# Attention pipeline rework: full-height masked-key score matmuls, two alternating score banks, split key/query semaphores, and the output stages moved one step earlier

A Trainium2 kernel in raw Bass, reviewed for correctness before it was run.

## The reference

~~~python
import numpy as np
import jax
import jax.numpy as jnp
def _softmax(x, axis=-1):
    return jax.nn.softmax(x, axis=axis)
def _gelu(x):
    return jax.nn.gelu(x, approximate=True)
def _silu(x):
    return jax.nn.silu(x)
def _sigmoid(x):
    return jax.nn.sigmoid(x)
def _layernorm(x, axis=-1, eps=1e-05):
    m = jnp.mean(x, axis=axis, keepdims=True)
    v = jnp.var(x, axis=axis, keepdims=True)
    return (x - m) / jnp.sqrt(v + eps)
def _scatter_add(tgt, idx, src, axis=0):
    return tgt.at[idx].add(src)
def _segment_sum(src, seg, n):
    return jax.ops.segment_sum(src, seg, n)
kernel_name = 'mk_rec_standalone_d1_rec_r8_6da5a6'
def setup_inputs(seed: int=0):
    np.random.seed(seed)
    _w = jnp.asarray
    def _rec_inputs():
        import jax
        import jax.numpy as jnp
        _rk = jax.random.key(seed)
        r_x = -0.000125008 + 0.999885 * jax.random.normal(jax.random.fold_in(_rk, 1), (512, 64, 128), jnp.float32)
        return r_x
    r_x = _rec_inputs()
    def _L0_rec_setup():
        import jax, jax.numpy as jnp
        import numpy as np
        B, N, D = (512, 64, 128)
        H, ATT = (8, 32)
        SCALE = ATT ** (-0.5)
        key = jax.random.key(seed)
        k1, k2, k3, k4, k5 = jax.random.split(key, 5)
        x = jax.random.normal(k1, (B, N, D), dtype=jnp.float32)
        W_Q = jax.random.normal(k2, (H, D, ATT), dtype=jnp.float32) * (2.0 / (D + ATT)) ** 0.5
        W_K = jax.random.normal(k3, (H, D, ATT), dtype=jnp.float32) * (2.0 / (D + ATT)) ** 0.5
        W_V = jax.random.normal(k4, (H, D, ATT), dtype=jnp.float32) * (2.0 / (D + ATT)) ** 0.5
        W_res = jax.random.normal(k5, (D, H * ATT), dtype=jnp.float32) * (2.0 / (D + H * ATT)) ** 0.5
        return {'x': x, 'W_Q': W_Q, 'W_K': W_K, 'W_V': W_V, 'W_res': W_res}
    _L0_rec_all = _L0_rec_setup()
    _L0_rec_in = {k: v for k, v in _L0_rec_all.items() if k in ('W_Q', 'W_K', 'W_V', 'W_res')}
    del _L0_rec_all
    return {'r_x': r_x, 'L0_rec_W_Q': _L0_rec_in['W_Q'], 'L0_rec_W_K': _L0_rec_in['W_K'], 'L0_rec_W_V': _L0_rec_in['W_V'], 'L0_rec_W_res': _L0_rec_in['W_res']}
def reference(r_x, L0_rec_W_Q, L0_rec_W_K, L0_rec_W_V, L0_rec_W_res):
    import jax
    import jax.numpy as jnp
    def _L0_rec_ref(x, W_Q, W_K, W_V, W_res):
        import jax, jax.numpy as jnp
        import numpy as np
        B, N, D = (512, 64, 128)
        H, ATT = (8, 32)
        SCALE = ATT ** (-0.5)
        Q = jnp.einsum('bnd,hdk->bhnk', x, W_Q)
        K = jnp.einsum('bnd,hdk->bhnk', x, W_K)
        V = jnp.einsum('bnd,hdk->bhnk', x, W_V)
        scores = jnp.einsum('bhnk,bhmk->bhnm', Q, K) * SCALE
        attn = jax.nn.softmax(scores, axis=-1)
        ctx = jnp.einsum('bhnm,bhmk->bhnk', attn, V)
        ctx = ctx.transpose(0, 2, 1, 3).reshape(x.shape[0], x.shape[1], H * ATT)
        res = x @ W_res
        return jax.nn.relu(ctx + res)
    y = _L0_rec_ref(r_x, L0_rec_W_Q, L0_rec_W_K, L0_rec_W_V, L0_rec_W_res)
    return y
_drawn_inputs = setup_inputs
def setup_inputs(seed=0):
    import zlib
    import numpy as np
    out = dict(_drawn_inputs(seed))
    spreads = {}
    factors = {}
    for name, (base, spread) in spreads.items():
        noise = np.random.default_rng([zlib.crc32(name.encode()), seed]).standard_normal(out[name].shape)
        drawn = base * np.exp(spread * noise) if base else spread * noise
        out[name] = jnp.asarray(drawn.astype(out[name].dtype))
    for name, factor in factors.items():
        out[name] = (out[name] * factor).astype(out[name].dtype)
    return out
~~~

## The kernel before

This version passed the check below.

~~~python
import concourse.bass as bass
from concourse import mybir
from contextlib import ExitStack
def build_attention_program(nc: bass.Bass, x_t: bass.AP, w_t: bass.AP, out: bass.AP):
    fp32 = mybir.dt.float32
    fp32r = mybir.dt.float32r
    ALU = mybir.AluOpType
    ACT = mybir.ActivationFunctionType
    AX = mybir.AxisListType
    D, TOKENS = x_t.shape
    F = out.shape[1]
    N, ATT = 64, 32
    H = F // ATT
    HP = H // 2
    SCALE = float(ATT) ** -0.5
    TILE = 128
    TB = TILE // N
    PAIR = 2 * TILE
    GT = 4
    GROUP = GT * TILE
    GROUPS = TOKENS // GROUP
    TILES = TOKENS // TILE
    CHUNKS = F // 128
    BODY = 2 * GT
    TURNS = TILES // BODY - 2
    LAST_STEP = TILES + 2
    ctx = ExitStack()
    with ctx:
        def sb(name, shape, dt=fp32):
            return ctx.enter_context(nc.sbuf_tensor(name, shape, dt))
        def bank(name):
            return ctx.enter_context(nc.psum_tensor(name, [128, 512], fp32))
        def sem(name):
            return ctx.enter_context(nc.semaphore(name))
        w_in = sb("w_in", [128, 4 * F])
        w_hi = sb("w_hi", [128, 4 * F], fp32r)
        w_lo = sb("w_lo", [128, 4 * F], fp32r)
        x_in = [sb(f"x_in{i}", [128, GROUP]) for i in range(2)]
        x_hi = [sb(f"x_hi{i}", [128, PAIR], fp32r) for i in range(4)]
        x_lo = [sb(f"x_lo{i}", [128, PAIR], fp32r) for i in range(4)]
        qT = [sb(f"qT{i}", [128, CHUNKS, PAIR]) for i in range(2)]
        kT = [sb(f"kT{i}", [128, CHUNKS, 2, PAIR]) for i in range(2)]
        probs = [sb(f"probs{i}", [128, 2, H // 2, N]) for i in range(2)]
        row_max = [sb(f"row_max{i}", [128, 2, H // 2]) for i in range(2)]
        probs_t = sb("probs_t", [128, HP, TILE])
        v_blocks = [sb(f"v_blocks{i}", [128, TB, HP, 2, ATT + 1]) for i in range(2)]
        inv_sum = sb("inv_sum", [128, H])
        head_out = sb("head_out", [128, H, ATT])
        out_sb = [sb(f"out_sb{i}", [128, GT, F]) for i in range(2)]
        identity = sb("identity", [128, 128])
        parity = sb("parity", [128, 2])
        key_bank = bank("key_bank")
        query_bank = bank("query_bank")
        score_banks = ctx.enter_context(nc.psum_tensor("score_banks", [128, 2, 512], fp32))
        probs_t_bank = bank("probs_t_bank")
        v_bank = bank("v_bank")
        ctx_bank = bank("ctx_bank")
        res_bank = bank("res_bank")
        key_psum = key_bank[:, :].rearrange("p (c n) -> p c n", c=CHUNKS)
        query_psum = query_bank[:, :].rearrange("p (c n) -> p c n", c=CHUNKS)
        score = score_banks[:, :, 0:H // 2 * N].rearrange("p r (q m) -> p r q m", m=N)
        ctx_psum = ctx_bank[:, 0:H * (ATT + 1)].rearrange("p (h e) -> p h e", h=H)
        w_loaded = [sem(f"w_loaded{i}") for i in range(2)]
        x_loaded = [sem(f"x_loaded{i}") for i in range(2)]
        stored = [sem(f"stored{i}") for i in range(2)]
        pool_steps = sem("pool_steps")
        constants = sem("constants")
        w_rounded = sem("w_rounded")
        w_split = sem("w_split")
        x_rounded = sem("x_rounded")
        x_split = sem("x_split")
        qk_projected = sem("qk_projected")
        qk_copied = sem("qk_copied")
        scores_begun = sem("scores_begun")
        scored = sem("scored")
        maxed = sem("maxed")
        scores_shifted = sem("scores_shifted")
        exped = sem("exped")
        transposed = sem("transposed")
        probs_t_copied = sem("probs_t_copied")
        v_projected = sem("v_projected")
        v_copied = sem("v_copied")
        res_projected = sem("res_projected")
        attended = sem("attended")
        inverted = sem("inverted")
        scaled = sem("scaled")
        res_added = sem("res_added")
        finished = sem("finished")
        block = ctx.enter_context(nc.Block())
        def tile(turn, s):
            return turn * BODY + s
        def pair(turn, s):
            return turn * (BODY // 2) + s // 2
        def real(turn, s):
            return not isinstance(turn, int) or 0 <= tile(turn, s) < TILES
        def reaches(count, least):
            return not isinstance(count, int) or count >= least
        def run_steps(eng, step):
            for t in range(BODY):
                step(0, t)
            with eng.Fori(1, TURNS + 1) as turn:
                for s in range(BODY):
                    step(turn, s)
            for t in range((TURNS + 1) * BODY, LAST_STEP + 1):
                step(TURNS + 1, t - (TURNS + 1) * BODY)
        @block.sync
        def _(sp):
            def load(g, i):
                sp.dma_start(x_in[i][:, :], x_t[:, bass.ds(g * GROUP, GROUP)]).then_inc(x_loaded[i], 16)
            def store(g, i):
                sp.wait_ge(finished, g * GT + GT)
                rows = out[bass.ds(g * GROUP, GROUP), :].rearrange("(t p) f -> p t f", p=TILE)
                sp.dma_start(rows, out_sb[i][:, :, :]).then_inc(stored[i], 16)
            sp.dma_start(w_in[:, 0:2 * F], w_t[:, 0:2 * F]).then_inc(w_loaded[0], 16)
            load(0, 0)
            sp.dma_start(w_in[:, 2 * F:], w_t[:, 2 * F:]).then_inc(w_loaded[1], 16)
            load(1, 1)
            with sp.Fori(0, GROUPS // 2 - 1) as turn:
                for i in range(2):
                    sp.wait_ge(x_split, turn * 4 + (2 * i + 2))
                    load(turn * 2 + (i + 2), i)
                    store(turn * 2 + i, i)
            for i in range(2):
                store(GROUPS - 2 + i, i)
            for i in range(2):
                sp.wait_ge(stored[i], 16 * (GROUPS // 2))
        @block.gpsimd
        def _(pool):
            count = 0
            def in_turn(instruction):
                nonlocal count
                count += 1
                instruction.then_inc(pool_steps, 1)
                pool.wait_ge(pool_steps, count)
            in_turn(nc.gpsimd.memset(identity[:, :], 0.0))
            in_turn(nc.gpsimd.memset(parity[:, :], 0.0))
            for i in range(2):
                in_turn(nc.gpsimd.memset(v_blocks[i][:, :, :, :, :], 0.0))
            in_turn(nc.gpsimd.affine_select(out=identity[:, :], in_=identity[:, :], compare_op=ALU.not_equal,
                                            fill=1.0, base=0, pattern=[[-1, 128]], channel_multiplier=1))
            for q in range(4):
                in_turn(nc.gpsimd.memset(parity[32 * q:32 * q + 32, q % 2:q % 2 + 1], 1.0))
            for i in range(2):
                for j in range(2):
                    last = nc.gpsimd.memset(v_blocks[i][64 * j:64 * j + 64, :, :, j, ATT:ATT + 1], 1.0)
                    if (i, j) != (1, 1):
                        in_turn(last)
            last.then_inc(constants, 1)
        @block.tensor
        def _(pe):
            def three_products(psum, w_cols, s, x_cols, x_stationary):
                hi, lo = x_hi[s // 2 % 4], x_lo[s // 2 % 4]
                for n, (w, x) in enumerate(((w_lo, hi), (w_hi, lo), (w_hi, hi))):
                    stationary, moving = w[:, w_cols], x[:, x_cols]
                    if x_stationary:
                        stationary, moving = moving, stationary
                    last = nc.tensor.matmul(psum, stationary, moving, start=(n == 0), stop=(n == 2))
                return last
            def project_qk(turn, s, is_q):
                k = pair(turn, s) * 2 + is_q
                pe.wait_ge(x_split, pair(turn, s) + 1)
                if reaches(pair(turn, s), 1):
                    pe.wait_ge(qk_copied, k - 1)
                for c in range(CHUNKS):
                    col = (1 - is_q) * F + c * 128
                    last = three_products((query_psum if is_q else key_psum)[:, c, :], slice(col, col + 128),
                                          s, slice(0, PAIR), False)
                last.then_inc(qk_projected, 1)
            def scores(turn, s):
                i, u, t = s // 2 % 2, s % 2, tile(turn, s)
                if u == 0:
                    pe.wait_ge(qk_copied, pair(turn, s) * 2 + 2)
                if reaches(t, 1):
                    pe.wait_ge(scores_shifted, t)
                pe.sem_inc(scores_begun, 1)
                for c in range(CHUNKS):
                    for b in range(TB):
                        tok = slice(u * TILE + b * N, u * TILE + b * N + N)
                        for r in range(2):
                            rows = slice(64 * r, 64 * r + 64)
                            last = nc.tensor.matmul(
                                score[64 * b:64 * b + 64, r, 2 * c:2 * c + 2, :],
                                qT[i][rows, c, tok], kT[i][rows, c, :, tok], start=True, stop=True)
                last.then_inc(scored, 1)
            def transposes(turn, s):
                pe.wait_ge(exped, tile(turn, s) + 1)
                for hp in range(HP):
                    c, r = hp // 2, hp % 2
                    last = nc.tensor.transpose(probs_t_bank[:, 128 * hp:128 * hp + 128],
                                               probs[s % 2][:, r, 2 * c:2 * c + 2, :].rearrange("p j m -> p (j m)"),
                                               identity[:, :])
                last.then_inc(transposed, 1)
            def project_v(turn, s):
                t, u = tile(turn, s), s % 2
                if reaches(t, 1):
                    pe.wait_ge(v_copied, t)
                three_products(v_bank[:, 0:F], slice(2 * F, 3 * F), s, slice(u * TILE, u * TILE + TILE),
                               True).then_inc(v_projected, 1)
            def project_res(turn, s):
                t, u = tile(turn, s), s % 2
                if reaches(t, 1):
                    pe.wait_ge(res_added, t)
                three_products(res_bank[:, 0:F], slice(3 * F, 4 * F), s, slice(u * TILE, u * TILE + TILE),
                               True).then_inc(res_projected, 1)
            def attend(turn, s):
                t = tile(turn, s)
                if reaches(t, 1):
                    pe.wait_ge(scaled, t)
                pe.wait_ge(v_copied, t + 1)
                pe.wait_ge(probs_t_copied, t + 1)
                for hp in range(HP):
                    for b in range(TB):
                        last = nc.tensor.matmul(
                            ctx_psum[64 * b:64 * b + 64, 2 * hp:2 * hp + 2, :],
                            probs_t[:, hp, 64 * b:64 * b + 64], v_blocks[s % 2][:, b, hp, :, :],
                            start=True, stop=True)
                last.then_inc(attended, 1)
            def step(turn, s):
                if real(turn, s - 2):
                    transposes(turn, s - 2)
                if real(turn, s):
                    scores(turn, s)
                if real(turn, s + 2):
                    project_qk(turn, s + 2, s % 2)
                if real(turn, s - 1):
                    project_v(turn, s - 1)
                if real(turn, s - 2):
                    project_res(turn, s - 2)
                    attend(turn, s - 2)
            pe.wait_ge(w_split, 1)
            project_qk(0, 0, 0)
            project_qk(0, 0, 1)
            pe.wait_ge(w_split, 2)
            pe.wait_ge(constants, 1)
            run_steps(pe, step)
        @block.scalar
        def _(act):
            def copy_qk(turn, s, is_q):
                q, i = pair(turn, s), s // 2 % 2
                act.wait_ge(qk_projected, q * 2 + (is_q + 1))
                if not is_q and reaches(q, 2):
                    act.wait_ge(scored, q * 2 - 2)
                if is_q:
                    last = nc.scalar.activation(qT[i][:, :, :], query_psum, ACT.Copy)
                else:
                    for j in range(2):
                        last = nc.scalar.activation(kT[i][:, :, j, :], key_psum, ACT.Copy, scale=parity[:, j:j + 1])
                last.then_inc(qk_copied, 1)
            def copy_probs_t(turn, s):
                act.wait_ge(transposed, tile(turn, s) + 1)
                nc.scalar.activation(probs_t[:, :, :], probs_t_bank[:, :].rearrange("p (c n) -> p c n", c=HP),
                                     ACT.Copy).then_inc(probs_t_copied, 1)
            def copy_v(turn, s):
                t = tile(turn, s)
                act.wait_ge(v_projected, t + 1)
                if reaches(t, 2):
                    act.wait_ge(attended, t - 1)
                for b in range(TB):
                    v = v_bank[64 * b:64 * b + 64, 0:F].rearrange("p (c j k) -> p j c k", c=HP, j=2)
                    for j in range(2):
                        last = nc.scalar.activation(v_blocks[s % 2][64 * j:64 * j + 64, b, :, j, 0:ATT],
                                                    v[:, j, :, :], ACT.Copy)
                last.then_inc(v_copied, 1)
            def exp(turn, s):
                act.wait_ge(scores_shifted, tile(turn, s) + 1)
                nc.scalar.activation(probs[s % 2][:, :, :, :], probs[s % 2][:, :, :, :], ACT.Exp,
                                     scale=SCALE).then_inc(exped, 1)
            def step(turn, s):
                if real(turn, s - 2):
                    copy_probs_t(turn, s - 2)
                if real(turn, s + 2):
                    copy_qk(turn, s + 2, s % 2)
                if real(turn, s - 1):
                    copy_v(turn, s - 1)
                if real(turn, s):
                    exp(turn, s)
            act.wait_ge(constants, 1)
            copy_qk(0, 0, 0)
            copy_qk(0, 0, 1)
            run_steps(act, step)
        @block.vector
        def _(dve):
            def split_w(half):
                cols = slice(half * 2 * F, (half + 1) * 2 * F)
                dve.wait_ge(w_loaded[half], 16)
                nc.vector.tensor_copy(w_hi[:, cols], w_in[:, cols]).then_inc(w_rounded, 1)
                dve.wait_ge(w_rounded, half + 1)
                nc.vector.tensor_tensor(w_lo[:, cols], w_in[:, cols], w_hi[:, cols].bitcast(fp32),
                                        ALU.subtract).then_inc(w_split, 1)
            def x_pair(s):
                return x_in[s // GT % 2][:, s // 2 % 2 * PAIR:s // 2 % 2 * PAIR + PAIR]
            def round_x(turn, s):
                q = pair(turn, s)
                dve.wait_ge(x_loaded[s // GT % 2], turn * 16 + (s // BODY) * 16 + 16)
                if reaches(q, 4):
                    dve.wait_ge(res_projected, q * 2 - 6)
                nc.vector.tensor_copy(x_hi[s // 2 % 4][:, :], x_pair(s)).then_inc(x_rounded, 1)
            def rest_x(turn, s):
                dve.wait_ge(x_rounded, pair(turn, s) + 1)
                nc.vector.tensor_tensor(x_lo[s // 2 % 4][:, :], x_pair(s), x_hi[s // 2 % 4][:, :].bitcast(fp32),
                                        ALU.subtract).then_inc(x_split, 1)
            def maxima(turn, s):
                dve.wait_ge(scored, tile(turn, s) + 1)
                nc.vector.tensor_reduce(out=row_max[s % 2][:, :, :], in_=score, axis=AX.X,
                                        op=ALU.max).then_inc(maxed, 1)
            def shift(turn, s):
                dve.wait_ge(maxed, tile(turn, s) + 1)
                nc.vector.tensor_tensor(probs[s % 2][:, :, :, :], score,
                                        row_max[s % 2][:, :, :].unsqueeze(3).to_broadcast([128, 2, H // 2, N]),
                                        ALU.subtract).then_inc(scores_shifted, 1)
            def invert_sums(turn, s):
                dve.wait_ge(attended, tile(turn, s) + 1)
                nc.vector.reciprocal(inv_sum[:, :], ctx_psum[:, :, ATT]).then_inc(inverted, 1)
            def scale_context(turn, s):
                dve.wait_ge(inverted, tile(turn, s) + 1)
                nc.vector.tensor_tensor(head_out[:, :, :], ctx_psum[:, :, 0:ATT],
                                        inv_sum[:, :].unsqueeze(2).to_broadcast([128, H, ATT]),
                                        ALU.mult).then_inc(scaled, 1)
            def add_residual(turn, s):
                t, i, u = tile(turn, s), s // GT % 2, s % GT
                if u == 0 and reaches(t, BODY):
                    dve.wait_ge(stored[i], turn * 16 + (s // BODY) * 16)
                dve.wait_ge(scaled, t + 1)
                dve.wait_ge(res_projected, t + 1)
                nc.vector.tensor_tensor(out_sb[i][:, u, :], res_bank[:, 0:F],
                                        head_out[:, :, :].rearrange("p h k -> p (h k)"),
                                        ALU.add).then_inc(res_added, 1)
            def relu(turn, s):
                o = out_sb[s // GT % 2][:, s % GT, :]
                dve.wait_ge(res_added, tile(turn, s) + 1)
                nc.vector.tensor_scalar(o, o, 0.0, None, ALU.max).then_inc(finished, 1)
            def step(turn, s):
                behind = real(turn, s - 3)
                if behind:
                    invert_sums(turn, s - 3)
                if s % 2 == 0 and real(turn, s + 4):
                    round_x(turn, s + 4)
                if behind:
                    scale_context(turn, s - 3)
                if s % 2 == 1 and real(turn, s + 4):
                    rest_x(turn, s + 4)
                if behind:
                    add_residual(turn, s - 3)
                if real(turn, s):
                    maxima(turn, s)
                if behind:
                    relu(turn, s - 3)
                if real(turn, s):
                    shift(turn, s)
            split_w(0)
            round_x(0, 0)
            rest_x(0, 0)
            split_w(1)
            round_x(0, 2)
            rest_x(0, 2)
            run_steps(dve, step)
def kernel(r_x, L0_rec_W_Q, L0_rec_W_K, L0_rec_W_V, L0_rec_W_res):
    import numpy as np
    import concourse.bacc as bacc
    from concourse.bass_utils import run_bass_kernel_spmd
    B, N, D = r_x.shape
    H, _, ATT = L0_rec_W_Q.shape
    F = H * ATT
    x_t = np.ascontiguousarray(np.asarray(r_x).reshape(B * N, D).transpose(1, 0))
    per_head = [np.asarray(w).transpose(1, 0, 2).reshape(D, F) for w in (L0_rec_W_Q, L0_rec_W_K, L0_rec_W_V)]
    w_t = np.ascontiguousarray(np.concatenate(per_head + [np.asarray(L0_rec_W_res)], axis=1))
    nc = bacc.Bacc("TRN2", target_bir_lowering=False, num_devices=1)
    x_dram = nc.dram_tensor("x_t", x_t.shape, mybir.dt.float32, kind="ExternalInput").ap()
    w_dram = nc.dram_tensor("w_t", w_t.shape, mybir.dt.float32, kind="ExternalInput").ap()
    out_dram = nc.dram_tensor("out", (B * N, F), mybir.dt.float32, kind="ExternalOutput").ap()
    build_attention_program(nc, x_dram, w_dram, out_dram)
    r = run_bass_kernel_spmd(nc, [{"x_t": x_t, "w_t": w_t}], core_ids=[0])
    return r.results[0]["out"].reshape(B, N, F)
~~~

## The change

The scores are now computed with all 128 contraction rows. Keys are copied four times per chunk, each copy masked to one head by `head_rows`, so a single matmul per chunk and block yields four heads. The scores of one tile then fill one PSUM bank, so two banks alternate between tiles and the tensor engine can score tile t while the vector engine still reduces tile t-1. Key and query hand-offs get separate semaphores, and attend, residual and scaling move up so that a tile leaves the pipeline two steps after it is scored.

~~~diff
--- before.py
+++ after.py
@@ -20,11 +20,12 @@
     GROUP = GT * TILE
     GROUPS = TOKENS // GROUP
     TILES = TOKENS // TILE
     CHUNKS = F // 128
+    HC = 128 // ATT
     BODY = 2 * GT
     TURNS = TILES // BODY - 2
-    LAST_STEP = TILES + 2
+    LAST_STEP = TILES + 1
     ctx = ExitStack()
     with ctx:
         def sb(name, shape, dt=fp32):
             return ctx.enter_context(nc.sbuf_tensor(name, shape, dt))
@@ -38,28 +39,28 @@
         x_in = [sb(f"x_in{i}", [128, GROUP]) for i in range(2)]
         x_hi = [sb(f"x_hi{i}", [128, PAIR], fp32r) for i in range(4)]
         x_lo = [sb(f"x_lo{i}", [128, PAIR], fp32r) for i in range(4)]
         qT = [sb(f"qT{i}", [128, CHUNKS, PAIR]) for i in range(2)]
-        kT = [sb(f"kT{i}", [128, CHUNKS, 2, PAIR]) for i in range(2)]
-        probs = [sb(f"probs{i}", [128, 2, H // 2, N]) for i in range(2)]
-        row_max = [sb(f"row_max{i}", [128, 2, H // 2]) for i in range(2)]
+        kT = [sb(f"kT{i}", [128, CHUNKS, HC, PAIR]) for i in range(2)]
+        probs = [sb(f"probs{i}", [128, H, N]) for i in range(2)]
+        row_max = [sb(f"row_max{i}", [128, H]) for i in range(2)]
         probs_t = sb("probs_t", [128, HP, TILE])
         v_blocks = [sb(f"v_blocks{i}", [128, TB, HP, 2, ATT + 1]) for i in range(2)]
         inv_sum = sb("inv_sum", [128, H])
         head_out = sb("head_out", [128, H, ATT])
         out_sb = [sb(f"out_sb{i}", [128, GT, F]) for i in range(2)]
         identity = sb("identity", [128, 128])
-        parity = sb("parity", [128, 2])
+        head_rows = sb("head_rows", [128, HC])
         key_bank = bank("key_bank")
         query_bank = bank("query_bank")
-        score_banks = ctx.enter_context(nc.psum_tensor("score_banks", [128, 2, 512], fp32))
+        score_bank = [bank(f"score_bank{i}") for i in range(2)]
         probs_t_bank = bank("probs_t_bank")
         v_bank = bank("v_bank")
         ctx_bank = bank("ctx_bank")
         res_bank = bank("res_bank")
         key_psum = key_bank[:, :].rearrange("p (c n) -> p c n", c=CHUNKS)
         query_psum = query_bank[:, :].rearrange("p (c n) -> p c n", c=CHUNKS)
-        score = score_banks[:, :, 0:H // 2 * N].rearrange("p r (q m) -> p r q m", m=N)
+        score = [b[:, :].rearrange("p (h m) -> p h m", h=H) for b in score_bank]
         ctx_psum = ctx_bank[:, 0:H * (ATT + 1)].rearrange("p (h e) -> p h e", h=H)
         w_loaded = [sem(f"w_loaded{i}") for i in range(2)]
         x_loaded = [sem(f"x_loaded{i}") for i in range(2)]
         stored = [sem(f"stored{i}") for i in range(2)]
@@ -68,11 +69,12 @@
         w_rounded = sem("w_rounded")
         w_split = sem("w_split")
         x_rounded = sem("x_rounded")
         x_split = sem("x_split")
-        qk_projected = sem("qk_projected")
-        qk_copied = sem("qk_copied")
-        scores_begun = sem("scores_begun")
+        keys_projected = sem("keys_projected")
+        queries_projected = sem("queries_projected")
+        keys_copied = sem("keys_copied")
+        queries_copied = sem("queries_copied")
         scored = sem("scored")
         maxed = sem("maxed")
         scores_shifted = sem("scores_shifted")
         exped = sem("exped")
@@ -132,15 +134,15 @@
                 count += 1
                 instruction.then_inc(pool_steps, 1)
                 pool.wait_ge(pool_steps, count)
             in_turn(nc.gpsimd.memset(identity[:, :], 0.0))
-            in_turn(nc.gpsimd.memset(parity[:, :], 0.0))
+            in_turn(nc.gpsimd.memset(head_rows[:, :], 0.0))
             for i in range(2):
                 in_turn(nc.gpsimd.memset(v_blocks[i][:, :, :, :, :], 0.0))
             in_turn(nc.gpsimd.affine_select(out=identity[:, :], in_=identity[:, :], compare_op=ALU.not_equal,
                                             fill=1.0, base=0, pattern=[[-1, 128]], channel_multiplier=1))
-            for q in range(4):
-                in_turn(nc.gpsimd.memset(parity[32 * q:32 * q + 32, q % 2:q % 2 + 1], 1.0))
+            for q in range(HC):
+                in_turn(nc.gpsimd.memset(head_rows[ATT * q:ATT * q + ATT, q:q + 1], 1.0))
             for i in range(2):
                 for j in range(2):
                     last = nc.gpsimd.memset(v_blocks[i][64 * j:64 * j + 64, :, :, j, ATT:ATT + 1], 1.0)
                     if (i, j) != (1, 1):
@@ -156,39 +158,35 @@
                         stationary, moving = moving, stationary
                     last = nc.tensor.matmul(psum, stationary, moving, start=(n == 0), stop=(n == 2))
                 return last
             def project_qk(turn, s, is_q):
-                k = pair(turn, s) * 2 + is_q
-                pe.wait_ge(x_split, pair(turn, s) + 1)
-                if reaches(pair(turn, s), 1):
-                    pe.wait_ge(qk_copied, k - 1)
+                q = pair(turn, s)
+                pe.wait_ge(x_split, q + 1)
+                if reaches(q, 1):
+                    pe.wait_ge(queries_copied if is_q else keys_copied, q)
                 for c in range(CHUNKS):
                     col = (1 - is_q) * F + c * 128
                     last = three_products((query_psum if is_q else key_psum)[:, c, :], slice(col, col + 128),
                                           s, slice(0, PAIR), False)
-                last.then_inc(qk_projected, 1)
+                last.then_inc(queries_projected if is_q else keys_projected, 1)
             def scores(turn, s):
                 i, u, t = s // 2 % 2, s % 2, tile(turn, s)
                 if u == 0:
-                    pe.wait_ge(qk_copied, pair(turn, s) * 2 + 2)
-                if reaches(t, 1):
-                    pe.wait_ge(scores_shifted, t)
-                pe.sem_inc(scores_begun, 1)
+                    pe.wait_ge(keys_copied, pair(turn, s) + 1)
+                    pe.wait_ge(queries_copied, pair(turn, s) + 1)
+                if reaches(t, 2):
+                    pe.wait_ge(scores_shifted, t - 1)
                 for c in range(CHUNKS):
                     for b in range(TB):
                         tok = slice(u * TILE + b * N, u * TILE + b * N + N)
-                        for r in range(2):
-                            rows = slice(64 * r, 64 * r + 64)
-                            last = nc.tensor.matmul(
-                                score[64 * b:64 * b + 64, r, 2 * c:2 * c + 2, :],
-                                qT[i][rows, c, tok], kT[i][rows, c, :, tok], start=True, stop=True)
+                        last = nc.tensor.matmul(score[s % 2][64 * b:64 * b + 64, HC * c:HC * c + HC, :],
+                                                qT[i][:, c, tok], kT[i][:, c, :, tok], start=True, stop=True)
                 last.then_inc(scored, 1)
             def transposes(turn, s):
                 pe.wait_ge(exped, tile(turn, s) + 1)
                 for hp in range(HP):
-                    c, r = hp // 2, hp % 2
                     last = nc.tensor.transpose(probs_t_bank[:, 128 * hp:128 * hp + 128],
-                                               probs[s % 2][:, r, 2 * c:2 * c + 2, :].rearrange("p j m -> p (j m)"),
+                                               probs[s % 2][:, 2 * hp:2 * hp + 2, :].rearrange("p j m -> p (j m)"),
                                                identity[:, :])
                 last.then_inc(transposed, 1)
             def project_v(turn, s):
                 t, u = tile(turn, s), s % 2
@@ -216,37 +214,39 @@
                             start=True, stop=True)
                 last.then_inc(attended, 1)
             def step(turn, s):
                 if real(turn, s - 2):
-                    transposes(turn, s - 2)
+                    attend(turn, s - 2)
                 if real(turn, s):
                     scores(turn, s)
+                if real(turn, s - 1):
+                    transposes(turn, s - 1)
                 if real(turn, s + 2):
                     project_qk(turn, s + 2, s % 2)
+                if real(turn, s):
+                    project_v(turn, s)
                 if real(turn, s - 1):
-                    project_v(turn, s - 1)
-                if real(turn, s - 2):
-                    project_res(turn, s - 2)
-                    attend(turn, s - 2)
+                    project_res(turn, s - 1)
             pe.wait_ge(w_split, 1)
             project_qk(0, 0, 0)
             project_qk(0, 0, 1)
             pe.wait_ge(w_split, 2)
             pe.wait_ge(constants, 1)
             run_steps(pe, step)
         @block.scalar
         def _(act):
-            def copy_qk(turn, s, is_q):
+            def copy_keys(turn, s, heads):
                 q, i = pair(turn, s), s // 2 % 2
-                act.wait_ge(qk_projected, q * 2 + (is_q + 1))
-                if not is_q and reaches(q, 2):
+                act.wait_ge(keys_projected, q + 1)
+                if heads[0] == 0 and reaches(q, 2):
                     act.wait_ge(scored, q * 2 - 2)
-                if is_q:
-                    last = nc.scalar.activation(qT[i][:, :, :], query_psum, ACT.Copy)
-                else:
-                    for j in range(2):
-                        last = nc.scalar.activation(kT[i][:, :, j, :], key_psum, ACT.Copy, scale=parity[:, j:j + 1])
-                last.then_inc(qk_copied, 1)
+                for h in heads:
+                    last = nc.scalar.activation(kT[i][:, :, h, :], key_psum, ACT.Copy, scale=head_rows[:, h:h + 1])
+                if heads[-1] == HC - 1:
+                    last.then_inc(keys_copied, 1)
+            def copy_queries(turn, s):
+                act.wait_ge(queries_projected, pair(turn, s) + 1)
+                nc.scalar.activation(qT[s // 2 % 2][:, :, :], query_psum, ACT.Copy).then_inc(queries_copied, 1)
             def copy_probs_t(turn, s):
                 act.wait_ge(transposed, tile(turn, s) + 1)
                 nc.scalar.activation(probs_t[:, :, :], probs_t_bank[:, :].rearrange("p (c n) -> p c n", c=HP),
                                      ACT.Copy).then_inc(probs_t_copied, 1)
@@ -262,22 +262,26 @@
                                                     v[:, j, :, :], ACT.Copy)
                 last.then_inc(v_copied, 1)
             def exp(turn, s):
                 act.wait_ge(scores_shifted, tile(turn, s) + 1)
-                nc.scalar.activation(probs[s % 2][:, :, :, :], probs[s % 2][:, :, :, :], ACT.Exp,
+                nc.scalar.activation(probs[s % 2][:, :, :], probs[s % 2][:, :, :], ACT.Exp,
                                      scale=SCALE).then_inc(exped, 1)
             def step(turn, s):
-                if real(turn, s - 2):
-                    copy_probs_t(turn, s - 2)
+                if real(turn, s - 1):
+                    exp(turn, s - 1)
+                    copy_v(turn, s - 1)
+                if s % 2 == 1 and real(turn, s + 2):
+                    copy_keys(turn, s + 2, (2, 3))
+                if real(turn, s - 1):
+                    copy_probs_t(turn, s - 1)
                 if real(turn, s + 2):
-                    copy_qk(turn, s + 2, s % 2)
-                if real(turn, s - 1):
-                    copy_v(turn, s - 1)
-                if real(turn, s):
-                    exp(turn, s)
+                    if s % 2 == 0:
+                        copy_keys(turn, s + 2, (0, 1))
+                    else:
+                        copy_queries(turn, s + 2)
             act.wait_ge(constants, 1)
-            copy_qk(0, 0, 0)
-            copy_qk(0, 0, 1)
+            copy_keys(0, 0, (0, 1, 2, 3))
+            copy_queries(0, 0)
             run_steps(act, step)
         @block.vector
         def _(dve):
             def split_w(half):
@@ -300,14 +304,16 @@
                 nc.vector.tensor_tensor(x_lo[s // 2 % 4][:, :], x_pair(s), x_hi[s // 2 % 4][:, :].bitcast(fp32),
                                         ALU.subtract).then_inc(x_split, 1)
             def maxima(turn, s):
                 dve.wait_ge(scored, tile(turn, s) + 1)
-                nc.vector.tensor_reduce(out=row_max[s % 2][:, :, :], in_=score, axis=AX.X,
+                nc.vector.tensor_reduce(out=row_max[s % 2][:, :], in_=score[s % 2], axis=AX.X,
                                         op=ALU.max).then_inc(maxed, 1)
             def shift(turn, s):
                 dve.wait_ge(maxed, tile(turn, s) + 1)
-                nc.vector.tensor_tensor(probs[s % 2][:, :, :, :], score,
-                                        row_max[s % 2][:, :, :].unsqueeze(3).to_broadcast([128, 2, H // 2, N]),
+                if reaches(tile(turn, s), 2):
+                    dve.wait_ge(transposed, tile(turn, s) - 1)
+                nc.vector.tensor_tensor(probs[s % 2][:, :, :], score[s % 2],
+                                        row_max[s % 2][:, :].unsqueeze(2).to_broadcast([128, H, N]),
                                         ALU.subtract).then_inc(scores_shifted, 1)
             def invert_sums(turn, s):
                 dve.wait_ge(attended, tile(turn, s) + 1)
                 nc.vector.reciprocal(inv_sum[:, :], ctx_psum[:, :, ATT]).then_inc(inverted, 1)
@@ -329,23 +335,23 @@
                 o = out_sb[s // GT % 2][:, s % GT, :]
                 dve.wait_ge(res_added, tile(turn, s) + 1)
                 nc.vector.tensor_scalar(o, o, 0.0, None, ALU.max).then_inc(finished, 1)
             def step(turn, s):
-                behind = real(turn, s - 3)
+                behind = real(turn, s - 2)
                 if behind:
-                    invert_sums(turn, s - 3)
+                    invert_sums(turn, s - 2)
                 if s % 2 == 0 and real(turn, s + 4):
                     round_x(turn, s + 4)
                 if behind:
-                    scale_context(turn, s - 3)
+                    scale_context(turn, s - 2)
                 if s % 2 == 1 and real(turn, s + 4):
                     rest_x(turn, s + 4)
                 if behind:
-                    add_residual(turn, s - 3)
+                    add_residual(turn, s - 2)
                 if real(turn, s):
                     maxima(turn, s)
                 if behind:
-                    relu(turn, s - 3)
+                    relu(turn, s - 2)
                 if real(turn, s):
                     shift(turn, s)
             split_w(0)
             round_x(0, 0)
~~~

## The check

The check is the build for the chip, then a run in the instruction-level simulator with its race detector on. The run must end, and the outputs must be finite and agree with the reference within bounds. The ways it can end:

A. it passes
B. a data race: two accesses to the same memory (SBUF, PSUM or DRAM) that nothing orders, a PSUM bank conflict among them
C. a semaphore race: a wait that different increments can meet, or an increment or clear that is not ordered with a wait and can change what the wait sees
D. deadlock or hang: instructions wait on each other for ever, whether the build finds the cycle, the simulator stops, or the run times out
E. NaN or inf turns up in an output or on the way
F. wrong values: finite, but they differ from the reference by more than the check allows
G. a read of memory that was never written or still holds another tile's data, or an access out of bounds
H. the build refuses the kernel: no space, an operand or instruction that the hardware rules do not allow, or a check of the builder such as low-precision accumulation
I. the chip stops the program with an error

## The review, before the run

Sizes: TILES=256, BODY=8, TURNS=30, H=8, HC=4, CHUNKS=2. At step t:
- PE runs attend(t-2), scores(t), transposes(t-1), project_qk(t+2), project_v(t), project_res(t-1).
- ACT runs exp(t-1), copy_v(t-1), copy_probs_t(t-1) and the key or query copies for t+2.
- DVE finishes t-2 but for its relu, then does maxima(t), relu(t-2) and shift(t).

**Trip ends.** Steps 0–7, 8–247 in the loop, then 248–257. The last step has s=9, so `real(turn, s - 2)` reaches tile 255 in attend, add_residual and relu. `finished` ends at 256, which the last store needs. Negative s gives correct buffers: s=-1 selects x_hi[3] and u=1.

**Score banks.** PE writes `score[s % 2]`; DVE reads it in maxima and shift. `pe.wait_ge(scores_shifted, t - 1)` means tile t-2 is shifted, the previous user of that bank. Each tile fills 8×64 = 512 fp32, exactly one bank, and there are still eight banks in total. Both chunks use start=True in one bank. By the Trainium skill's PSUM page that clears bits, not data, and nothing accumulates here.

**Keys and queries.** kT and qT for pair q overwrite pair q-2, last read by scores(2q-3). `act.wait_ge(scored, q * 2 - 2)` covers that. It runs in the (0,1) half; the (2,3) half and copy_queries come later on ACT for the same pair. `keys_copied` rises once per pair, after head 3. The projection of pair q waits for count q, so key_bank and query_bank are free. Scores wait for pair+1 on both semaphores.

**probs.** Shift(t) overwrites the buffer of tile t-2 and waits for `transposed` ≥ t-1. Transposes(t-2) had itself waited for exp(t-2).

**probs_t and probs_t_bank.** This deserves the least trust, because no direct wait guards it.
- The bank: transposes(t-1) follows attend(t-2) on PE, and attend waited for `probs_t_copied` ≥ t-1. The copy of t-2 has therefore read the bank.
- The SBUF tile: copy_probs_t(t-1) overwrites what attend(t-2) reads. It waits for `transposed` ≥ t, raised after attend(t-2) in PE order. The skill's TensorE page says matmuls complete in program order, and the old version leaned on the same ordering.

**v, ctx, res.** project_v(t) waits for v_copied ≥ t. copy_v(t) waits for attended ≥ t-1, which frees v_blocks[t%2]. Attend waits for the previous tile to be scaled, and project_res for the previous tile to be added.

**x ring.** round_x of pair q waits for res_projected ≥ 2q-6, meaning tile 2q-7. That tile's project_v now runs one step before its project_res, so its reads are covered. x_split was waited for in project_qk two steps before project_v.

**Deadlock.** PE step t waits on:
- copy_probs_t(t-2) and copy_queries from ACT step t-1, which need only PE work up to step t-1;
- exp(t-1) and copy_v(t-1), the first items of ACT step t, which need DVE shift(t-1) and PE project_v(t-1);
- add_residual(t-2) in DVE step t, which needs attend(t-2), first in PE step t, and project_res(t-2) from PE step t-1.

No edge points forward. Start-up closes too: step 0 needs only the prologue copies and x_split 2. SP stores and loads have slack, since relu now comes one step earlier.

**Removed `scores_begun`.** Nothing waited on it. Scores now have the form of attend: full rows, column halves at partitions 0 and 64, several waits followed by matmuls.

**Layout and build.** Chunk c holds heads 4c..4c+3 on 32 partitions each; `head_rows` masks exactly those. Transposes take heads 2hp and 2hp+1, matching v_blocks. The moving operand is 256 columns, within 512. kT grows to 8 KiB per buffer, far from the SBUF limit. Memset starts are 0/32/64/96, as before. No removed name is still used.

**Numerics.** Masked rows add exact zeros, and the max is still subtracted before exp. All of head_rows is written before `constants` rises, and ACT waits for it.

Chances: A 92%, B 3%, C 1%, D 1%, E 0.5%, F 1%, G 0.5%, H 0.8%, I 0.2%.
Forecast: A

## The result

The version passed the check.

## Why

The check passed, so no unordered access was reported and no wait starved in this run. What follows comes from reading the code; every slip named is not run.

**Where attend stands on PE.** This carries most of the new schedule. Step t runs `attend(turn, s - 2)` first, then scores, then `transposes(turn, s - 1)`, and `project_res(turn, s - 1)` last. Attend waits with `pe.wait_ge(probs_t_copied, t + 1)` on its own tile number, so ACT has emptied `probs_t_bank` before the next transposes write it. The next copy into `probs_t` waits for `transposed`, which rises on PE only after that attend. The earlier version, which passed, relied on the same PE order for `probs_t`.

Left at the end of the step, as before, attend of tile t-2 would stand behind the transposes of tile t-1, and ACT could overwrite `probs_t` before attend read it. The bank would still be ordered, because those transposes wait for the exp of tile t-1, which stands behind the copy of tile t-2 on ACT. There would also be a cycle. On PE, project_res of tile t-1 would stand before attend of tile t-2. Project_res waits for `res_added` of tile t-2, which DVE raises only after invert_sums has seen `attended` for that tile, and the attend that raises it stands behind project_res.

**ACT order.** Exp, copy_v and copy_probs_t now all serve tile t-1 in one step, with exp first. In the old order copy_probs_t would stand before exp in the queue. It would wait for transposes that wait in `pe.wait_ge(exped, tile(turn, s) + 1)` for the exp behind it.

**Score banks.** Tile t uses `score[s % 2]`, and `pe.wait_ge(scores_shifted, t - 1)` means tile t-2 has been shifted. With a single bank that count would be one short, because DVE could still be reading tile t-1. A second chain gives the same order: the transposes of tile t-2 waited for its exp, and that exp waited for its shift. Each tile fills 8 × 64 = 512 fp32, one bank, and there are eight banks.

**probs.** `dve.wait_ge(transposed, tile(turn, s) - 1)` protects the buffer of tile t-2. PE order gives this too, since those transposes stand before scores of tile t, whose `scored` count the maxima awaits.

**kT and qT.** Pair q replaces pair q-2, last read by scores of tile 2q-3. `act.wait_ge(scored, q * 2 - 2)` stands before the first half of the key copies; the second half and the query copy follow on ACT. `keys_copied` rises once per pair, after head 3. Raised after each half, its count could be met with half the heads still stale, and scores would then be held by `queries_copied`, whose copy stands behind both halves on ACT.

**v_bank.** `pe.wait_ge(v_copied, t)` keeps project_v off the bank until ACT has read the previous tile. Attend's wait reaches only tile t-2, so it would not replace this one.

**Values.** `head_rows` has a one on the 32 rows of each head and zeros elsewhere. The 128-row product therefore adds only zeros from the other three heads. Transposes take heads 2hp and 2hp+1, matching `v_blocks`.

**Ends.** With 256 tiles the steps run to 257, and `s - 2` there is tile 255, so `finished` reaches 256. A bound one lower would leave the last store waiting.

**Not settled.** One pass does not show which of the doubled waits could be dropped. Nor does it show whether the change is faster, which was not measured.

## On a chip

No run on a chip is shown. The order around `probs_t` rests on PE finishing its instructions in program order, which the Trainium skill's page on TensorE states for matmuls while also saying that weight loads may be pulled ahead. The skill's ScalarE page says exp is a piecewise cubic with a measured error of up to 165 ULP on part of its range.

## The review in hindsight

The forecast was right. Two steps decided it. One was following `probs_t` and its bank separately through attend, copy and transposes. The other was listing which step each PE wait depends on and finding none that points forward.

There are small flaws. The review says of the probs_t pair that "no direct wait guards it". For the bank a wait does exist: attend's wait on `probs_t_copied`, ahead of the transposes on PE, as its own bullet then explains.

The deadlock list is incomplete. It counts `x_split` only for step 0. In later even steps the key projection needs rest_x from the DVE step before, where it stands ahead of maxima. That edge also points backwards, so the conclusion holds.

The review gives one wait each for the score banks, `probs` and kT. Each is also ordered by a longer chain: through exp for the score banks and kT, and through PE order for `probs`. These places were safer than it made them look.

## What to carry to other kernels

When pipeline stages are moved to an earlier step, recheck the order inside each engine's step as well as the wait counts. Two stages that used to serve different tiles may now serve the same one, and the old order can then close a cycle. When a buffer is doubled, change the index on the writer and on every reader together with the wait count. Where a buffer is protected only by the order of one engine's queue, find the instruction that carries that order before moving it.
